# A change to a kernel

A Trainium2 kernel in raw Bass. Each change is traced through the code before it is run; then its result is given, and at the end why.

## The inputs

From the reference program:

~~~python
kernel_name = 'mk_xattn_ffn_d2_seqx_r4_5add20'
~~~

The reference program's inputs, by name, type and shape:

~~~text
x: float32 [4, 512, 256]
ctx_1024: float32 [4, 512, 256]
L0_xattn_W_diff: float32 [256, 256]
L0_xattn_b_diff: float32 [256]
L0_xattn_ln_g: float32 [256]
L0_xattn_ln_b: float32 [256]
L0_xattn_W1: float32 [1024, 256]
L0_xattn_b1: float32 [1024]
L0_xattn_W2: float32 [256, 1024]
L0_xattn_b2: float32 [256]
L0_ffn_W_in: float32 [256, 256]
L0_ffn_b_in: float32 [256]
L0_ffn_W_gate: float32 [256, 8]
L0_ffn_b_gate: float32 [8]
L0_ffn_W1: float32 [8, 256, 1024]
L0_ffn_b1: float32 [8, 1024]
L0_ffn_W2: float32 [8, 1024, 256]
L0_ffn_b2: float32 [8, 256]
L0_ffn_W_out: float32 [256, 256]
L0_ffn_b_out: float32 [256]
L1_xattn_Wq: float32 [256, 256]
L1_xattn_bq: float32 [256]
L1_xattn_Wk: float32 [256, 256]
L1_xattn_bk: float32 [256]
L1_xattn_Wv: float32 [256, 256]
L1_xattn_bv: float32 [256]
L1_xattn_Wo: float32 [256, 256]
L1_xattn_bo: float32 [256]
L1_ffn_w_red: float32 [256, 16]
L1_ffn_wg: float32 [8, 16]
L1_ffn_W1: float32 [8, 256, 512]
L1_ffn_b1: float32 [8, 512]
L1_ffn_W2: float32 [8, 512, 256]
L1_ffn_b2: float32 [8, 256]
~~~

## The kernel

This version passes the check below. Parts that the changes do not touch are left out, as marked.

~~~python
import numpy as np
import concourse.bass as bass
from concourse import mybir
from contextlib import ExitStack
from itertools import islice
F32 = mybir.dt.float32
F32R = mybir.dt.float32r
F16 = mybir.dt.float16
I32 = mybir.dt.int32
U32 = mybir.dt.uint32
ALU = mybir.AluOpType
ACT = mybir.ActivationFunctionType
AX = mybir.AxisListType
NB, TB, P, D = 4, 4, 128, 256
NT = NB * TB
S = 512
E = 8
# ... lines 18 to 23 left out
K = 1024
CH = 1024
# ... lines 26 to 30 left out
LATE = 0, 0, 6, 6
# ... lines 32 to 36 left out
    def wait_ge(self, sem, value):
        if value > self.seen.get(sem.name, 0):
            self.eng.wait_ge(sem, value)
            self.seen[sem.name] = value
class Steps:
    def __init__(self, sem):
        self.sem, self.n, self.last = sem, {}, None
    def up(self, name):
        self.n[name] = self.n.get(name, 0) + 1
        self.last = (self.sem(name), self.n[name])
# ... lines 47 to 50 left out
        self.mm, self.ev, self.before = (full, use), (out, use), (out, use - 1)
class Ring:
    def __init__(self, aps, sem, ids, base, total):
        self.banks = [(aps[i], sem(f"mm_{BANK[i]}"), sem(f"ev_{BANK[i]}")) for i in ids]
        self.base, self.total, self.at = base, total, 0
# ... lines 56 to 61 left out
    def ahead(self):
        n, i = divmod(self.at, len(self.banks))
        return Bank(*self.banks[i], self.base[i] + n + 1)
    def rest(self, w):
        assert self.at == self.total, (self.at, self.total)
        for i, (_, _, out) in enumerate(self.banks):
            w.wait_ge(out, self.base[i] + (self.at + len(self.banks) - 1 - i) // len(self.banks))
def weave(*gens):
    gens = [g for g in gens if g is not None]
    while gens:
        for g in list(gens):
            if next(g, gens) is gens:
                gens.remove(g)
def beside(main, *sides, drain=True):
    due = [0.0] * len(sides)
    for _ in main:
# ... lines 78 to 82 left out
    for side, _ in sides:
        weave(side if drain else None)
def pause(n):
    for _ in range(n):
        yield
def chain(*gens):
    for g in gens:
        yield from g
# ... lines 91 to 94 left out
        self.nc, self.start, self.end, self.at = nc, start, start + length, start
# ... lines 96 to 103 left out
def build(nc, a, out):
    ctx = ExitStack()
    with ctx:
        sems = {}
        def sem(name):
            if name not in sems:
                sems[name] = ctx.enter_context(nc.semaphore("s_" + name))
            return sems[name]
        b0 = nc.sbuf_base + (-nc.sbuf_base) % 64
        PZ = Zone(nc, b0, 40 * K)
        WA = Zone(nc, PZ.end, 20 * K)
        SZ = Zone(nc, WA.end, 19 * K)
        MZ = Zone(nc, SZ.end, 128 * K)
        assert MZ.end <= nc.sbuf_usable_end
        X = PZ("X", 128, NT, D)
        ident, identh = PZ("ident", 128, 128), PZ("identh", 128, 128, dt=F16)
        bc_off = PZ.at
        bc = PZ("bc", 128, 7, D)
        bgate = PZ("bgate", 128, E)
        Win_off = PZ.at
        Win = PZ("Win", 128, 2, D)
        bin_off = PZ.at
        bin_ = PZ("bin_", 128, D)
        Wg = PZ("Wg", 128, 2, E)
        Wout_off = PZ.at
# ... lines 129 to 134 left out
        W1x = [WA(f"W1x_{i}", 128, 2 * H0, dt=F16) for i in range(2)]
        W2x = [WA(f"W2x_{i}", 128, 8 * D, dt=F16) for i in range(2)]
        WdT = WA("WdT", 128, 2, D)
        lng, lnb, bdiff, b2a, bout, bo, bv = (bc[:, i, :] for i in range(7))
        ww, d01 = PZ("ww", 128, 3, NT), PZ("d01", 128, NT)
        tei0 = [PZ(f"tei0_{i}", 1, N0) for i in range(3)]
        iotah, uh, oh = (PZ(n, 128, 128, dt=F16) for n in ("iotah", "uh", "oh"))
        def stats(zone, name, n):
            return zone("st" + name, 128, n, 6), zone("mv" + name, 128, n, 2), zone("ve" + name, 128, n), zone("nt" + name, 128, 4 * n)
        LNZ = Zone(nc, SZ.start + 16 * K, 3 * K)
        lnq, lno = ([stats(LNZ, f"{k}{i}", 4) for i in range(2)] for k in "qo")
        lnx = [stats(LNZ, "x0", 4), stats(LNZ, "x1", 4 * (NB - 1))]
# ... lines 147 to 150 left out
        TZ = Zone(nc, LNZ.at, LNZ.end - LNZ.at)
# ... lines 152 to 160 left out
        vz = Zone(nc, SZ.start, 16 * K)
        VW = [z(f"VW{i}", 128, 4, D + 1) for i, z in enumerate((vz, vz, MZ, MZ))]
        UZ = MZ("UZ", 128, 4, D)
        stage = [MZ.at, MZ.at + 4 * K, MZ.at + 8 * K]
        Q = [MZ(f"Q{i}", 128, 4, D) for i in (1, 2)]
        HT = [MZ("HT0", 128, 2, 2, S, dt=F16)]
        XB = MZ("XB", 128, 4, D)
        Q.insert(0, MZ("Q0", 128, 4, D))
        HT.append(MZ("HT1", 128, 2, 2, S, dt=F16))
        gt_at = MZ.at
        G32 = [MZ(f"G32_{i}", 128, S) for i in range(4)]
        GT = [MZ(f"GT{i}", 128, 2, S, dt=F16) for i in range(8)]
        FZ = Zone(nc, MZ.at, MZ.end - MZ.at)
        gz = Zone(nc, gt_at, 40 * K)
        KVC = [gz(f"KVC{i}", 128, 2, S) for i in range(2)]
# ... lines 176 to 181 stand in the diff
        lnm = [stats(FZ, f"m{i}", 4) for i in range(2)]
        XZ = Zone(nc, SZ.start, 16 * K)
        XN = XZ("XN", 128, 4, D)
        XTH = XZ("XTH", 128, 4, D)
        HL = XZ("HL", 128, 4, 2 * D, dt=F16)
# ... lines 187 to 193 stand in the diff
                n1, n2 = E * 128, E * D
                def blocks(name, n, os):
                    return [nc.alloc_sbuf_tensor_at(f"{name}{L}_{i}", [128, n], F16, offset=o) for i, o in enumerate(os)]
                self.w1h, self.w1l, self.w2 = (
                    blocks(name, n, [o + 2 * n * i for o in os for i in range(k)])
                    for name, n, os, k in zip(("w1h", "w1l", "w2_"), (n1, n1, 2 * n2), starts, (hc, hc, hc // 2)))
                w2 = [t[:, :].rearrange("p (e x n) -> p e x n", x=2, n=D) for t in self.w2]
                self.w2h, self.w2l = ([t[:, :, i, :] for t in w2] for i in range(2))
                k = hc // 4 * 2 + 1
                width, dt = ((2 * D, F16), (2 * D + 2, F32))[L]
                self.xr = [(rows or rings)(f"xr{L}_{i}", 128, width, dt=dt) for i in range(XR[L])]
                self.xt = [rings(f"xt{L}_{i}", 128, 4, TOK, dt=F16) for i in range(2)]
                self.ob = [rings(f"ob{L}_{i}", 128, D) for i in range(3)]
                self.m32 = [rings(f"m32_{L}_{i}", 128, 4, TOK) for i in range(2)]
                self.mh = [rings(f"mh{L}_{i}", 128, 4, TOK, dt=F16) for i in range(k)]
                self.ml = [rings(f"ml{L}_{i}", 128, 4, TOK, dt=F16) for i in range(k)]
                self.rows = nc.dram_tensor(f"rows{L}", (NT * P, width), dt, kind="Internal").ap()
                self.outs = (nc.dram_tensor("outs0", (2 * NT * P + n * TOK, D), F32, kind="Internal").ap() if L == 0
                             else out.rearrange("b s d -> (b s) d"))
        class Split2:
            def __init__(self, *zones):
                self.zones = zones
            def __call__(self, name, *shape, dt=F32):
                n = 2 if dt == F16 else 4
                for s in shape[1:]:
                    n *= s
                z = next(z for z in self.zones if z.at + n + (-n) % 32 <= z.end)
                return z(name, *shape, dt=dt)
        E0 = Experts(0, [[MZ.start + (o + d) * K for d in (0, s)] for o, s in ((0, 32), (16, 32), (64, 32))], 8, N0, ACT.Relu, b1m, b2m0, tei0, Split2(
            Zone(nc, WA.start + 12 * K, 8 * K), Zone(nc, SZ.start, 16 * K)))
        class Routing:
            def __init__(self, L, ns, n, small, big, te, gi, di):
# ... lines 226 to 228 left out
                self.M, self.Mc, self.ms = small(f"M{L}", 128, 4, E, dt=F16), small(f"Mc{L}", 128, E, dt=F16), small(f"ms{L}", 128, E)
# ... lines 230 to 233 left out
                self.sel, self.le, self.V = small(f"sel{L}", 128, n, dt=F16), small(f"le{L}", 128, n, dt=F16), small(f"V{L}", 128, 128, dt=F16)
                self.a1, self.a2, self.a3 = (small(f"a{i}_{L}", 128, n) for i in range(3))
                self.Q, self.R = big(f"Qh{L}", 128, ns * 4, 128, dt=F16), big(f"Rh{L}", 128, ns * 4, 128, dt=F16)
        R0 = Routing(0, 2, N0, FZ, XZ, tei0, gi0, di0)
        GB = [nc.alloc_sbuf_tensor_at(f"GB{b}", [128, 4, 2, D], F32, offset=MZ.start + (32 + 8 * b if b < 2 else 96 + 8 * b) * K) for b in range(NB)]
        cz = Split2(Zone(nc, WA.start, 18 * K), Zone(nc, SZ.start, 16 * K))
        MO = [cz(f"MO{i}", 128, 4, D) for i in range(2)]
        MT = [cz(f"MT{i}", 128, 2, S) for i in range(2)]
        AT = Zone(nc, MZ.start, 128 * K)
# ... lines 243 to 245 left out
        EZ = Split2(Zone(nc, WA.start, 18 * K), Zone(nc, SZ.start, 16 * K))
        EX = [EZ(f"EX{i}", 128, 2, S) for i in range(8)]
        LZ = Zone(nc, bin_off, K)
        ln3 = [stats(LZ, "a0", 4), stats(LZ, "a1", 12)]
        shift = [LZ("shift0", 128, 4), LZ("shift1", 128, 12)]
        MT_off, QHL_off, CX_off = WA.start + 18 * K, AT.at, AT.at + 4 * K
        QHL = [AT("QHL0", 128, 2, S, dt=F32R)]
        CX = AT("CX", 128, 4, D)
        QHL.append(nc.alloc_sbuf_tensor_at("QHL1", [128, 2, S], F32R, offset=AT.at))
        XQ = AT("XQ", 128, 4, D)
        XTR = AT("XTR", 128, 2, S)
        last_zone = AT.at
        MTR = nc.alloc_sbuf_tensor_at("MTR", [128, S], F32R, offset=MT_off)
# ... lines 259 to 261 left out
        OS = [nc.alloc_sbuf_tensor_at(f"OS{i}", [128, S], F32, offset=o) for i, o in enumerate((Win_off, Wout_off))]
        kd = nc.dram_tensor("kd", (NB, 2, 128, 2, S), F32, kind="Internal").ap()
        qd = nc.dram_tensor("qd", (NB, 2, 128, 2, S), F32, kind="Internal").ap()
        md = nc.dram_tensor("md", (NB, NH, S), F32, kind="Internal").ap()
        vd = nc.dram_tensor("vd", (NB, 128, 4, NH, 32), F32, kind="Internal").ap()
        BZ = Zone(nc, bc_off, 5 * K)
# ... lines 268 to 273 left out
        HZ1 = Zone(nc, MZ.start + 16 * K, 16 * K)
        HL1 = HZ1("HL1", 128, 4, 2 * D, dt=F16)
        R1 = Routing(1, 1, N1, HZ1, HZ1, tei1, gi1, di1)
        VA_off = MZ.start + 80 * K
        SR1 = [nc.alloc_sbuf_tensor_at(f"SR1_{i}", [128, CH], F32, offset=VA_off + 4 * K * i) for i in range(2)]
        SR1 += [nc.alloc_sbuf_tensor_at(f"SR1_{i + 2}", [128, CH], F32, offset=last_zone + 4 * K * i) for i in range(4)]
        SR2 = [nc.alloc_sbuf_tensor_at(f"SR2_{i}", [128, CH], F32, offset=VA_off + 4 * K * i) for i in range(4)]
        XT1 = nc.alloc_sbuf_tensor_at("XT1", [128, 2, S], F32, offset=QHL_off)
        XR1 = nc.alloc_sbuf_tensor_at("XR1", [16, S], F32, offset=MT_off)
        EZ1 = Split2(Zone(nc, WA.start, 18 * K), Zone(nc, SZ.start, 16 * K))
        b2m1 = EZ1("b2m1", 128, E * D)
        E1 = Experts(1, [[o, o + 8 * K] for o in (MZ.start + 32 * K, MZ.start + 48 * K)] + [[MZ.start + 64 * K, last_zone]], 4, N1, ACT.Gelu, b1m1, b2m1, tei1, EZ1,
                     rows=Split2(Zone(nc, MZ.start, 16 * K), *EZ1.zones))
# ... lines 287 to 292 left out
        for name, ids, total in (
# ... lines 294 to 298 left out
            for k, i in enumerate(ids):
                uses[BANK[i]] = uses.get(BANK[i], 0) + (total + len(ids) - 1 - k) // len(ids)
        def ring(name):
            return Ring(bank_ap, sem, *ring_of[name])
        def cut(hi, lo, src):
            return [(src[:, c:c + CH], hi[:, c:c + CH], lo[:, c:c + CH]) for c in range(0, hi.shape[1], CH)]
        def blocks(hi, lo, src):
            k = len(hi)
            n = src.shape[1] // (E * k)
            m = CH // n
            sv = src.rearrange("p (e c n) -> p e c n", c=k, n=n)
            if len(hi[0].shape) == 2:
                hi, lo = ([t[:, :].rearrange("p (e n) -> p e n", n=n) for t in x] for x in (hi, lo))
            return [(sv[:, e0:e0 + m, c, :], hi[c][:, e0:e0 + m, :], lo[c][:, e0:e0 + m, :]) for c in range(k) for e0 in range(0, E, m)]
# ... lines 313 to 315 left out
        def entries(engine, table, j, k, top):
            _, found = nc.values_load_multi_w_load_instructions(
# ... lines 318 to 322 left out
        def back_first(xs):
            return xs[len(xs) // 2:] + xs[:len(xs) // 2]
        def turn(n, k):
# ... lines 326 to 335 stand in the diff
                slot = slot_of[tag, i] = ("p" if tag == "p" else "w") + str(turns[i])
                loaded_chunks[slot] = loaded_chunks.get(slot, 0) + 16
                chunk_dma[tag, i] = (sem("d_" + slot), loaded_chunks[slot])
# ... lines 339 to 341 left out
        def lo_token(tag, i=-1):
            return sem("w_lo"), chunk_at[tag] + (i if i >= 0 else len(splits[tag][0]) - 1) + 1
# ... lines 344 to 355 left out
        def nop(*_):
# ... lines 357 to 359 left out
        def order(p):
            p["start"]()
            kvs = chain(*[p["kv"](b) for b in range(NB)])
            h0 = chain(p["pre"](0), p["s_exp"](0))
            p["kv_load"](0)
            next(h0)
            p["kv_load"](1)
            p["loads1"]()
            sp0 = p["split"]("a")
# ... lines 369 to 396 stand in the diff
            for g in mix:
                next(g)
            p["clear"](0)
            weave(mix[0])
            p["norms"]([0])
            beside(chain(*mix[1:]), (p["qprep"](0), QR))
            p["first_loaded"]()
            weave(p["load_v"](0))
            p["clear"](1)
            weave(p["load_v"](1))
            p["norms"]([1, 2, 3])
            m0 = p["maxima"](0)
            beside(islice(m0, 40), (p["qprep"](1), 1.0))
# ... lines 410 to 413 left out
            tails, down = {}, p["split"]("o")
            for b in range(NB):
# ... lines 416 to 420 left out
                beside(p["attend"](b, tails),
                       (chain(tails[b - 1] if b else nothing(), p["load_v"](b + 1) if 1 <= b < NB - 1 else nothing(),
                              p["qprep"](b + 2) if b + 2 < NB else nothing(),
                              chain(p["split"]("n"), islice(down, 1), pause(6), islice(down, 4), pause(4), islice(down, 4)) if last else nothing()), 1.0 if b else 1.3),
                       (gates(range(NB - 1)) if last else chain(nothing() if b else m0, p["maxima"](b + 1, b + 2 if b + 2 < NB else None)),
                        1.1 if b else 1.6))
            p["attend_done"]()
            weave(islice(tails[NB - 1], 8))
            beside(chain(tails[NB - 1], gates([NB - 1])), (down, 0.3), drain=False)
            p["route"](R1)
            ex = p["experts"](E1)
            next(ex)
            weave(down)
            weave(ex)
            p["finish"]()
        def sync_program(sync):
            w = Waits(sync)
            n = {}
            bO, M, S2, s2 = ring("o"), ring("M"), ring("S2"), []
            def load(name, o, i):
                n[name] = n.get(name, 0) + 16
                return sync.dma_start(o, i).then_inc(sem("d_" + name), 16)
# ... lines 443 to 448 left out
            def start_biases():
                load("wa", WdT[:, :, :], a["WdT"])
                for i, name in enumerate(["L0_xattn_ln_g", "L0_xattn_ln_b", "L0_xattn_b_diff", "L0_xattn_b2", "L0_ffn_b_out",
# ... lines 452 to 457 left out
            def loads1():
                load("x1", X[:, 4:8, :], xv[1])
# ... lines 460 to 483 left out
            def split(tag):
                chunks, ring, turns = splits[tag]
                def fetch(i):
# ... lines 487 to 496 stand in the diff
                        w.wait_ge(bO.banks[0][2], bO.base[0] + 4 * NB)
                    if turns[i] in turns[:i]:
                        w.wait_ge(*lo_token(tag, i - 1 - turns[i - 1::-1].index(turns[i])))
# ... lines 500 to 508 stand in the diff
                    fetch(i)
                yield
                for i in range(len(chunks)):
# ... lines 512 to 522 stand in the diff
                for s in range(2):
                    r0 = (s * NT + 4 * b) * P
                    load(f"g{b}", GB[b][:, :, s, :], E0.outs[r0:r0 + S].rearrange("(t p) d -> p t d", p=128))
                yield
                yield from pause(5)
            def qprep(b):
# ... lines 529 to 532 left out
                for c in range(2):
                    w.wait_ge(*M.take().ev)
                    load(f"qw{c}", qd[b].rearrange("q p c n -> p q c n")[:, :, c, :], QHL[c][:, :, :].bitcast(F32))
                    if b == 0 and c == 1:
# ... lines 537 to 539 left out
                        for j in range(2):
                            for g, x in enumerate((0, 0, 1)):
# ... lines 542 to 544 left out
            def load_half(b, half):
                sl = slice(4 * half, 4 * half + 4)
                for c in range(2):
                    w.wait_ge(sem(f"d_kw{c}"), 16 * (b + 1))
                if b >= 2:
                    for k in s2[64 * (b - 2) + 32 * half + 29:64 * (b - 2) + 32 * half + 32]:
                        w.wait_ge(*k.ev)
                sv = kd[b].rearrange("q (j r b) c n -> j q r (b c) n", j=2, r=16)
                for j in range(2):
                    for g, x in enumerate((0, 1, 0)):
                        r0 = 64 * j + 16 * g
                        load(f"ks{b % 2}{half}", KS[b % 2][r0:r0 + 16, sl, :].bitcast(F32), sv[j, x][:, sl])
# ... lines 557 to 571 left out
            def maxima(b, ahead=None):
                for half in range(2):
                    for t in range(4):
                        if ahead is not None and (half, t) == (1, 3):
                            load_half(ahead, 0)
                        for _ in range(4):
# ... lines 578 to 581 left out
                    load("md", md[b][8 * half:8 * half + 8], MTR[0:8, :].bitcast(F32))
                    w.wait_ge(sem("d_md"), n["md"])
                    for j in range(2):
                        load(f"qm{b % 2}{half}", QS[b % 3][64 * j + 48:64 * j + 49, 4 * half:4 * half + 4, :].bitcast(F32),
                             md[b].rearrange("(s j) n -> j s n", j=2)[j:j + 1, 4 * half:4 * half + 4])
# ... lines 587 to 610 left out
            def gate(b):
# ... lines 612 to 620 left out
                for _ in range(2):
# ... lines 622 to 625 left out
            def attend_done():
                w.wait_ge(*lo_token("n"))
                w.wait_ge(bO.banks[0][2], bO.base[0] + 4 * NB)
                load("b2", b2m1[:, :], a["L1_ffn_b2"].rearrange("e d -> (e d)").partition_broadcast(128))
            def finish():
                all_out(w, E1)
            order(dict(start=start, kv_load=kv_load, loads1=loads1, loads2=loads2, pre=pre, s_exp=lambda b: pause(4), rest=lambda b: pause(3 + RP),
# ... lines 633 to 639 stand in the diff
            o, cT, cY, S2, R = ring("o"), ring("cT"), ring("cY"), ring("S2"), ring("R")
            et, lt, placed_at, vw_done, wg_done = {}, {}, {}, {}, {}
            def fill(r, n):
                if n:
                    w.wait_ge(*r.ahead().before)
                    w.wait_ge(sem("idh"), 1)
                for _ in range(n):
                    pe.matmul(r.ahead().ap[:, 0:S], identh[:, :], identh[:, :].unsqueeze(1).to_broadcast([128, 4, 128]), start=True, stop=True)
            def transpose4(r, tiles):
                k = r.take()
                w.wait_ge(*k.before)
                for i, t in enumerate(tiles):
# ... lines 652 to 654 left out
            def pre(b):
                yield from pause(12)
                fill(T, (4, 3, 0, 0)[b])
# ... lines 658 to 676 left out
            def rest(b):
# ... lines 678 to 689 left out
                fill(T, (0, 4, 28, 12)[b])
# ... lines 691 to 694 left out
            def mlp(b):
                w.wait_ge(sem("h_hi"), b + 1)
                w.wait_ge(sem("h_lo"), b + 1)
                w.wait_ge(*lo_token("a", 1))
                for hc in range(8):
# ... lines 700 to 702 left out
                    for n, (wt, i, c) in enumerate(seq):
                        off = c * H0 + hc * 128
# ... lines 705 to 707 left out
                w.wait_ge(*lo_token("a"))
                for t in range(4):
                    k = Y.take()
                    w.wait_ge(*k.before)
                    for hc in range(8):
                        if t == 0 and hc == 6:
                            fill(T, (14, 13, 0, 0)[b])
                        w.wait_ge(sem("g_lo"), 8 * b + hc + 1)
# ... lines 716 to 817 left out
            def place(r, b, y):
                fill(y, ((0, 4, 4, 24), (0, 0, 2, 8))[r.L][b])
# ... lines 820 to 827 left out
            def route(r):
                if r is R1:
                    for x in (S2, o):
                        x.rest(w)
                y = Y if r is R0 else R
# ... lines 833 to 838 left out
                if r is R0:
                    fill(T, 6)
                w.wait_ge(*placed_at[r.L])
                pe.matmul(k2.ap[:, 0:r.n], r.V[:, :], r.sel[:, :], start=True, stop=True).then_inc(k2.full, 1)
            def experts(M):
                L, hc_n = M.L, M.hc
                for x in (T, Sx, Y) if L == 0 else (R, psum_m):
                    x.rest(w)
                eX, eU, eD = ring(f"eX{L}"), ring(f"eU{L}"), ring(f"eD{L}")
                def load(j):
                    if j == 0:
                        fill(eX, (8, 4)[L])
                    k = eX.take()
                    w.wait_ge(*k.before)
                    w.wait_ge(sem("idh"), 1)
                    w.wait_ge(*tile_dma("x", L, j))
                    kh = k.ap.bitcast(F16).rearrange("p (c n) -> p c n", c=8)
                    halves = M.xr[j % XR[0]][:, :] if L == 0 else M.xr[j % XR[1]][:, 0:D].bitcast(F16)
                    for c in range(4):
                        ins = pe.transpose(kh[:, c, :], halves[:, c * 128:(c + 1) * 128], identh[:, :])
                    ins.then_inc(k.full, 1)
                    return k
                def up(j):
                    if j == 0:
                        w.wait_ge(*lo_token("mn"[L]))
                    w.wait_ge(*kx[j].ev)
                    for hc in range(hc_n):
                        if hc % 4 == 0:
                            k = eU.take()
                            w.wait_ge(*k.before)
                        hi, lo = M.w1h[hc::hc_n], M.w1l[hc::hc_n]
                        seq = [(hi[0], 0), (hi[1], 1), (hi[0], 2), (hi[1], 3), (lo[0], 0), (lo[1], 1)]
                        h4 = hc % 4
                        for i, (wt, xc) in enumerate(seq):
                            ins = pe.matmul(k.ap[:, h4 * TOK:(h4 + 1) * TOK], wt[:, bass.ds(regs[j], 128)], M.xt[j % 2][:, xc, :],
                                            start=i == 0, stop=i == 5)
                        if h4 == 3:
                            ins.then_inc(k.full, 1)
# ... lines 877 to 889 stand in the diff
                        if hc == hc_n - 1:
                            ins.then_inc(k.full, 1)
                        yield
# ... lines 893 to 897 left out
                for j in range(M.n + lag):
                    ups = up(j) if j < M.n else nothing()
                    downs = down(j - lag) if j >= lag else nothing()
                    next(ups, None)
                    if L == 0 and j + 2 < M.n:
                        regs[j + 2] = entry(mybir.EngineType.PE, M.te[0], j + 2, (E - 1) * 128)
                    weave(ups, downs)
# ... lines 905 to 908 left out
                if L == 0:
                    for x in (eX, eU, eD):
                        x.rest(w)
            def combine(b):
                yield from pause(3)
                fill(cT, (46, 4, 8, 4)[b])
# ... lines 915 to 927 left out
            def qprep(b):
                yield from pause(5)
                fill(psum_m, (26, 0, 0, 0)[b])
# ... lines 931 to 939 left out
            def maxima(b, ahead=None):
                for half in range(2):
                    w.wait_ge(*q_loaded(b))
                    w.wait_ge(sem(f"d_ks{b % 2}{half}"), 96 * (b // 2 + 1))
                    for t in range(4):
                        for s in range(4 * half, 4 * half + 4):
                            if (b, half, t, s) == (0, 0, 0, 2):
                                fill(o, 24)
                            ks = [psum_m.take() for _ in range(2)]
                            for k in ks:
                                w.wait_ge(*k.before)
                            for j, k in enumerate(ks):
# ... lines 952 to 959 left out
            def attend(b, tails):
# ... lines 961 to 1004 left out
                def tail():
# ... lines 1006 to 1017 left out
                    fill(r, (0, 0, 0, 14)[b])
# ... lines 1019 to 1033 left out
            def gate(b):
                yield from pause(GAP)
                fill(psum_m, (5, 11, 8, 22)[b])
# ... lines 1037 to 1056 left out
                ranks(R1, b, psum_m)
                yield from pause(GAP)
                place(R1, b, psum_m)
                yield from pause(GAP)
# ... lines 1061 to 1067 stand in the diff
            o, cT, S2, R = ring("o"), ring("cT"), ring("S2"), ring("R")
            def bank(x):
                return x[:, 0:S]
            def read_out(r, dst, f=ACT.Copy, view=lambda x: x, **kw):
# ... lines 1072 to 1074 left out
            def pre(b):
                i = b % 2
                nt, sh, at = lnx[b > 0][3], shx[b > 0], 4 * (b - 1) if b else 0
# ... lines 1078 to 1083 left out
                for t in range(4):
                    ins = act.activation(TQ[:, t, :], X[:, 4 * b + t, :], ACT.Tanh, scale=nt[:, at + t:at + t + 1], bias=sh[:, at + t:at + t + 1],
# ... lines 1086 to 1090 left out
                for src, dst, o, done in ((TQ, LQ, 0, "lnq"), (TC, LC, 4, "ln")):
                    for t in range(4):
                        ins = act.activation(dst[:, t, :], src[:, t, :], ACT.Ln, scale=rr8[i][:, 8 + o + t:9 + o + t],
# ... lines 1094 to 1111 left out
            def mlp(b):
                if b == 0:
# ... lines 1114 to 1116 left out
                    w.wait_ge(*lo_token("a"))
                for hc in range(8):
                    k = Sx.take()
                    w.wait_ge(*k.mm)
                    w.wait_ge(sem("g_lo"), max(8 * b + hc - 3, 0))
                    for dst in (G32[hc % 4][:, :], GT[hc][:, 0, :]):
                        ins = act.activation(dst, k.ap, ACT.Gelu, bias=pp[:, 4 + hc:5 + hc], scale=1.0 / WS)
# ... lines 1124 to 1139 left out
                    yield
                Y.skip(4)
                yield from pause(4)
# ... lines 1143 to 1158 stand in the diff
                    yield
            def moe_pre(b):
                yield from pause(MP)
# ... lines 1162 to 1182 left out
            def route(r):
                te_at[r.L] = (Y if r is R0 else R).take().ev
                (Y if r is R0 else R).skip(1)
                if r is R0:
                    w.wait_ge(sem("d01"), 1)
                    act.activation(d01[:, :], d01[:, :], ACT.Exp).then_inc(sem("e01"), 1)
            def experts(M):
                L, hc_n = M.L, M.hc
                eU, eD = ring(f"eU{L}"), ring(f"eD{L}")
# ... lines 1192 to 1195 left out
                for j in range(M.n):
# ... lines 1197 to 1208 left out
                    eD.skip(1)
                if L == 0:
                    eD.rest(w)
# ... lines 1212 to 1224 left out
            def qprep(b):
                w.wait_ge(sem("ln3"), 2 if b else 1)
                w.wait_ge(sem("d_qw1"), 16 * b)
                at = 4 * (b - 1) if b else 0
# ... lines 1229 to 1242 left out
            def maxima(b, ahead=None):
                for half in range(2):
                    for _ in range(16):
# ... lines 1246 to 1282 left out
            def gate(b):
# ... lines 1284 to 1303 left out
                for _ in range(2):
                    psum_m.skip(1)
                    yield from pause(GAP)
# ... lines 1307 to 1313 stand in the diff
            cY, R = ring("cY"), ring("R")
            def rsqrt(x, n, tmp, parts=128):
                y, i1, t1, hv = (tmp[0:parts, k * n:(k + 1) * n] for k in range(4))
# ... lines 1317 to 1321 left out
                for _ in range(3):
# ... lines 1323 to 1328 left out
            def ln_sums(tiles, of, at=0, ready=None):
                for i, t in enumerate(tiles):
                    if ready:
                        w.wait_ge(*ready[i])
                    ins = v.bn_stats(of[0][:, at + i, :], t)
# ... lines 1334 to 1352 left out
            def start():
# ... lines 1354 to 1359 left out
                v.memset(R0.Mc[:, :], 0.0)
# ... lines 1361 to 1443 left out
            def mlp(b):
                q = Q[b % 3]
                for hc in range(8):
# ... lines 1447 to 1464 left out
                ins.then_inc(*c.up("x1"))
# ... lines 1466 to 1484 left out
                    yield
            def split(tag):
                chunks, bufs, turns = splits[tag]
# ... lines 1488 to 1495 stand in the diff
            def moe_pre(b):
                sc = ln_stats([X[:, 4 * b + t, :] for t in range(4)], lnm[b % 2], [(sem("x1"), b + 1)] * 4)
                w.wait_ge(sem("x_lo0"), b)
# ... lines 1499 to 1518 left out
                onehot(R0, idxu[:, 4 * b:4 * b + 4, :])
# ... lines 1520 to 1526 left out
                place(R0, b, Y)
                yield from pause(3)
                if b < NB - 1:
                    placed(R0, b, Y)
# ... lines 1531 to 1565 left out
            def onehot(r, idx):
# ... lines 1567 to 1574 left out
                ins.then_inc(*c.up("v"))
                w.wait_ge(*c.last)
                if ns == 2:
                    v.tensor_tensor(r.M[:, :, :], r.O[:, 0], r.O[:, 1], ALU.add).then_inc(*c.up(f"onehot{r.L}"))
# ... lines 1579 to 1584 stand in the diff
                for s in range(ns):
                    ins = v.tensor_tensor(r.tmp[:, s], r.O[:, s], ranks, ALU.mult)
                if not last:
                    ins.then_inc(k.out, 1)
# ... lines 1589 to 1635 left out
            def route(r):
# ... lines 1637 to 1648 left out
                hc = E0.hc if L == 0 else E1.hc
# ... lines 1650 to 1659 left out
                if L == 0:
                    v.tensor_tensor(d01[:, :], top[:, :, 1], top[:, :, 0], ALU.subtract).then_inc(*c.up("d01"))
                    w.wait_ge(sem("e01"), 1)
                    v.tensor_scalar(ww[:, 2, :], d01[:, :], 1.0, None, ALU.add, ALU.bypass).then_inc(*c.up("v"))
# ... lines 1664 to 1666 left out
                    v.tensor_tensor(ww[:, 1, :], d01[:, :], ww[:, 0, :], ALU.mult).then_inc(*c.up("ww"))
            def experts(M):
                L, hc_n = M.L, M.hc
                eX, eU, eD = ring(f"eX{L}"), ring(f"eU{L}"), ring(f"eD{L}")
                w.wait_ge(*c.last)
                def load(j):
                    k = eX.take()
                    w.wait_ge(*k.mm)
                    v.tensor_copy(M.xt[j % 2][:, :, :], k.ap.bitcast(F16)[:, 0:4 * TOK].rearrange("p (c n) -> p c n", c=4)).then_inc(k.out, 1)
# ... lines 1676 to 1762 left out
            def maxima(b, ahead=None):
                mx = MXB[b % 2]
                for half in range(2):
# ... lines 1766 to 1775 left out
                    w.wait_ge(sem("d_md"), 16 * (2 * b + half))
# ... lines 1777 to 1832 left out
            def gate(b):
# ... lines 1834 to 1855 left out
                bt = slice(4 * b, 4 * b + 4)
# ... lines 1857 to 1869 left out
                    placed(R1, b, psum_m)
                yield from pause(GAP)
            order(dict(start=start, kv_load=nop, loads1=nop, loads2=nop, pre=pre, s_exp=s_exp, rest=rest, mlp=mlp, kv=kv, split=split,
# ... lines 1873 to 1879 stand in the diff
            vw_done = {}
            def pre(b):
                yield from pause(9)
                w.wait_ge(sem("ln"), b + 1)
                for c in range(2):
                    cols = slice(c * 128, (c + 1) * 128)
# ... lines 1886 to 1915 left out
            def mlp(b):
                for hc in range(8):
                    w.wait_ge(*Sx.take().ev)
                    pool.tensor_tensor(GT[hc][:, 1, :], G32[hc % 4][:, :], GT[hc][:, 0, :], ALU.subtract).then_inc(sem("g_lo"), 1)
                    yield
                for _ in range(4):
# ... lines 1922 to 1924 left out
            def kv(b):
# ... lines 1926 to 1930 left out
                for _ in range(4):
# ... lines 1932 to 1934 left out
                for _ in range(4):
# ... lines 1936 to 1940 left out
            def moe_pre(b):
# ... lines 1942 to 1950 left out
                pool.dma_start(E0.rows[b * S:b * S + S].rearrange("(t p) d -> p t d", p=128), HL[:, :, :]).then_inc(sem("d_hl0"), 16)
# ... lines 1952 to 1955 left out
            def experts(M):
                L, r = M.L, (R0, R1)[M.L]
                eX, eD = ring(f"eX{L}"), ring(f"eD{L}")
# ... lines 1959 to 1964 left out
                def store(j):
                    w.wait_ge(*eD.take().ev if L == 0 else (sem("done"), j + 1))
# ... lines 1967 to 1978 left out
                ahead = (4, 6)[L]
                for j in range(ahead):
# ... lines 1981 to 1983 left out
                for j in range(M.n):
                    if j + ahead < M.n:
                        fetch(j + ahead)
# ... lines 1987 to 1993 left out
            def qprep(b):
# ... lines 1995 to 2007 left out
                for j in range(2):
                    for g, x in enumerate((0, 0, 1)):
# ... lines 2010 to 2019 left out
                pool.dma_start(E1.rows[b * S:b * S + S, 0:D].rearrange("(t p) d -> p t d", p=128), HL1[:, :, :].bitcast(F32)).then_inc(sem("d_hl1"), 16)
                yield from pause(4 * GAP + 2)
            order(dict(start=nop, kv_load=nop, loads1=nop, loads2=nop, pre=pre, s_exp=s_exp, rest=rest, mlp=mlp, kv=kv, split=skip_split,
# ... lines 2023 to 2029 stand in the diff
        block.scalar(scalar_program)
        block.vector(vector_program)
        block.tensor(tensor_program)
def layouts(v):
# ... lines 2034 to 2062 left out
    d["w2m0"] = c(v["L0_ffn_W2"].reshape(8, 8, 128, D).transpose(2, 0, 1, 3).reshape(128, -1))
# ... lines 2064 to 2073 left out
def kernel(**inputs):
# ... lines 2075 to 2078 left out
    aps = {n: nc.dram_tensor("in_" + n, x.shape, mybir.dt.from_np(x.dtype), kind="ExternalInput").ap()
           for n, x in arrays.items()}
    out = nc.dram_tensor("out_0", (NB, S, D), F32, kind="ExternalOutput").ap()
# ... lines 2082 to 2084 left out
~~~

## The check

Each version is built for the chip and then run in the instruction-level simulator with its race detector on. The run must end, and the outputs must be finite and agree with the reference within bounds. A version can fail by a data race, a semaphore race, a deadlock, NaN or inf, wrong values, a read of memory that it has not written, or a refusal by the build. The simulator fills memory that was never written with NaN and refuses most reads of bytes that still belong to an earlier tile. The race detector takes semaphore waits and drains, with what follows from them, as order. Queue order serves between TensorE's matmuls and transposes, except in the row-tile case below; on another engine it does not order a compute instruction's write after an earlier compute instruction's read, whatever the distance. It also counts as data races, when nothing orders them, two engines on one PSUM bank and 32-partition quadrant, reads included; two matmuls from different row tiles of one tiling mode into one bank and quadrant; and two Pool instructions in which different Q7 cores both read or both write the same 16 partitions, the cores being counted from each operand's start partition. A wait on an engine's compute instruction covers its earlier compute instructions. Most reads of SBUF or PSUM bytes last written under another tensor's name are refused, padding included.

## Change 1, to the kernel above

~~~diff
--- before.py
+++ after.py
@@ -176,6 +176,7 @@
         KHL = [gz(f"KHL{i}", 128, 2, S, dt=F32R) for i in range(2)]
         VAB = gz("VAB", 128, 4, NH, 32)
         SR0 = [gz(f"SR0_{i}", 128, CH) for i in range(3)]
+        SR_off = FZ.at
         SR = [FZ(f"SR{i}", 128, CH) for i in range(3)]
         SRS = [nc.alloc_sbuf_tensor_at(f"SRs{i}", [128, CH], F32, offset=o) for i, o in enumerate(stage)]
         lgz, top, idxu = FZ("lgz", 128, NT, E), FZ("top", 128, NT, 8), FZ("idxu", 128, NT, 8)
@@ -187,7 +188,8 @@
         gt = Zone(nc, SZ.start + 9 * K, 3 * K)
         WT, BT = gt("WT", 128, 4, 128), gt("BT", 128, 2, 128)
         b2m0 = nc.alloc_sbuf_tensor_at("b2m0", [128, E * D], F32, offset=WA.start)
-        SRW = [nc.alloc_sbuf_tensor_at(f"SRW{i}", [128, CH], F32, offset=WA.start + 4 * i * K) for i in range(3)]
+        PH = [nc.alloc_sbuf_tensor_at(f"PH{i}", [128, 4, 2, D], F16, offset=o) for i, o in enumerate((SR_off + 8 * K, SZ.start + 12 * K))]
+        w2_parked = nc.dram_tensor("w2_parked", (8, 128, 2 * E * D), F16, kind="Internal").ap()
         class Experts:
             def __init__(self, L, starts, hc, n, func, b1, b2, te, rings, rows=None):
                 self.L, self.hc, self.n, self.func, self.b1, self.b2, self.te = L, hc, n, func, b1, b2, te
@@ -326,10 +328,11 @@
             return [i % k for i in range(n)]
         splits = dict(a=(cut(*W1x, a["W1T"].rearrange("p c n -> p (c n)")) + cut(*W2x, a["W2T"].rearrange("p c n -> p (c n)")), SR0, turn(4, 3)),
                       m=(blocks(E0.w1h, E0.w1l, a["w1m0"]), SR + SRS, turn(8, 3) + [3, 4, 5, 0, 1, 2, 5, 0]),
-                      p=(blocks(E0.w2h, E0.w2l, a["w2m0"]), SRW + SR, [4, 5, 3, 0, 1, 2, 4, 5, 3, 0, 1, 2, 0, 1, 2, 0]),
+                      p=([(src, PH[i % 2][:, :, 0, :], PH[i % 2][:, :, 1, :]) for i, (src, _, _) in enumerate(blocks(E0.w2h, E0.w2l, a["w2m0"]))],
+                         SR[0:2], turn(16, 2)),
                       n=(blocks(E1.w1h, E1.w1l, a["w1m1"]), SR1, [2, 3, 4, 5, 0, 1, 2, 3]), o=(back_first(blocks(E1.w2h, E1.w2l, a["w2m1"])), SR2, [0, 1, 0, 1, 2, 3, 0, 1]))
         chunk_dma, chunk_at, slot_of, loaded_chunks, split_chunks = {}, {}, {}, {}, 0
-        for tag in "ampno":
+        for tag in "apmno":
             chunks, _, turns = splits[tag]
             chunk_at[tag] = split_chunks
             for i in range(len(chunks)):
@@ -369,28 +372,30 @@
             next(sp0)
             p["loads2"]()
             beside(h0, (kvs, 1.0), drain=False)
-            sp1 = p["split"]("m")
+            sp1, parks = p["split"]("m"), p["split"]("p")
             pres = chain(*[p["moe_pre"](b) for b in range(NB - 1)])
             last = p["moe_pre"](NB - 1)
             for b in range(NB):
-                if b == 2:
+                if b == 1:
+                    next(parks)
+                if b == 3:
                     next(sp1)
                 weave(chain(p["pre"](b + 1), p["s_exp"](b + 1)) if b + 1 < NB else None, p["rest"](b),
                       p["mlp"](b - 1) if b else kvs, None if b else sp0, chain(pause(LATE[b]), islice(pres, PRES[b])),
-                      chain(pause(LATE[b]), islice(sp1, 16)) if b == 3 else None)
+                      (islice(parks, 20), parks, chain(pause(LATE[b]), islice(sp1, 16)))[b - 1] if b else None)
                 if b == 0:
                     p["tables"]()
                 if b == 1:
                     p["gate_weights"]()
-            sp1 = chain(sp1, p["split"]("p"))
             m3 = p["mlp"](NB - 1)
             beside(islice(m3, 8), (pres, 1.0), drain=False)
             beside(m3, (pres, 2.0), (sp1, 2.0), drain=False)
             beside(last, (pres, 1.0), (islice(sp1, 16), 1.14), drain=False)
+            weave(sp1)
+            p["w2_loads"]()
             p["route"](R0)
             ex = p["experts"](E0)
             next(ex)
-            weave(sp1)
             weave(ex)
             p["combine_begin"]()
             mix = [p["combine"](b) for b in range(NB)]
@@ -487,10 +492,6 @@
                     if tag == "m" and i == 8:
                         w.wait_ge(sem("h_lo"), NB)
                         w.wait_ge(sem("x1"), NB - 1)
-                    if tag == "p" and i < 3:
-                        w.wait_ge(*lo_token("m", (12, 13, 15)[i]))
-                    if tag == "p" and i == 3:
-                        w.wait_ge(sem("x1"), NB)
                     if tag == "n" and i == 4:
                         w.wait_ge(bO.banks[0][2], bO.base[0] + 4 * (NB - 1))
                     if tag == "o" and i == 4:
@@ -500,9 +501,13 @@
                     src = chunks[i][0]
                     buf = ring[turns[i]][:, :]
                     load(slot_of[tag, i], shaped(buf, src), src)
-                ahead = 3 if tag in "mp" else 2 if tag == "o" else len(ring)
+                ahead = 3 if tag == "m" else 2 if tag == "o" else len(ring)
+                if tag == "p":
+                    w.wait_ge(*lo_token("a"))
                 if tag == "m":
-                    w.wait_ge(sem("x1"), 1)
+                    w.wait_ge(*lo_token("p"))
+                    for i in range(2):
+                        w.wait_ge(sem(f"d_park{i}"), 16 * 8)
                 if tag == "o":
                     w.wait_ge(*lo_token("n"))
                 for i in range(ahead):
@@ -512,11 +517,23 @@
                     yield
                     if i + ahead < len(chunks):
                         fetch(i + ahead)
-                    yield
+                    if tag == "p":
+                        w.wait_ge(*lo_token("p", i))
+                        half = slice(i % 2 * 4 * 2 * D, (i % 2 + 1) * 4 * 2 * D)
+                        load(f"park{i % 2}", w2_parked[i // 2][:, half].rearrange("p (e x n) -> p e x n", x=2, n=D), PH[i % 2][:, :, :, :])
+                    yield
+            def w2_loads():
+                w.wait_ge(sem("x1"), NB)
+                for hc in (2, 3, 4, 5, 0, 1, 6, 7):
+                    if hc == 0:
+                        w.wait_ge(*lo_token("m"))
+                    if hc == 7:
+                        w.wait_ge(sem("d01"), 1)
+                    load("w2", E0.w2[hc][:, :], w2_parked[hc])
             def experts(M):
                 yield
                 if M.L == 0:
-                    w.wait_ge(*lo_token("p"))
+                    w.wait_ge(sem("x1"), NB)
                     load("b2", b2m0[:, :], a["L0_ffn_b2"].rearrange("e d -> (e d)").partition_broadcast(128))
             def combine(b):
                 all_out(w, E0)
@@ -633,7 +650,7 @@
                        mlp=lambda b: pause(13), kv=kv, split=split, moe_pre=lambda b: pause(MP + 9), tables=nop, gate_weights=nop,
                        route=nop, experts=experts, combine_begin=nop, combine=combine, first_loaded=first_loaded, clear=clear, norms=nop, qprep=qprep, load_half=load_half,
                        load_v=load_v, maxima=maxima, attend_loads=attend_loads, attend=attend, wg_norm=lambda: M.skip(1), gate=gate,
-                       attend_done=attend_done, finish=finish))
+                       attend_done=attend_done, w2_loads=w2_loads, finish=finish))
         def tensor_program(pe):
             w = Waits(pe)
             T, Sx, Y, psum_m = ring("T"), ring("S"), ring("Y"), ring("M")
@@ -877,13 +894,15 @@
                         yield
                 def down(j):
                     if j == 0:
-                        fill(eD, (24, 0)[L])
-                        w.wait_ge(*lo_token("po"[L]))
+                        if L:
+                            w.wait_ge(*lo_token("o"))
                     k = eD.take()
                     w.wait_ge(*k.before)
                     for hc in range(hc_n):
                         x = j * (hc_n // 4) + hc // 4
                         w.wait_ge(sem(f"mid{L}"), x + 1)
+                        if L == 0:
+                            w.wait_ge(sem("d_w2"), 16 * (8 if hc == 7 else 7))
                         h, l = M.mh[x % len(M.mh)][:, hc % 4, :], M.ml[x % len(M.ml)][:, hc % 4, :]
                         pe.matmul(k.ap, h, M.w2[hc][:, bass.ds(regs[j] * 4, 2 * D)], start=hc == 0, stop=False)
                         ins = pe.matmul(k.ap[:, 0:D], l, M.w2[hc][:, bass.ds(regs[j] * 4, D)], start=False, stop=hc == hc_n - 1)
@@ -1061,7 +1080,7 @@
             order(dict(start=nop, kv_load=nop, loads1=nop, loads2=nop, pre=pre, s_exp=s_exp, rest=rest, mlp=mlp, kv=kv, split=skip_split,
                        moe_pre=moe_pre, tables=tables, gate_weights=gate_weights, route=route, experts=experts, combine_begin=nop, combine=combine, first_loaded=nop, clear=nop, norms=nop, qprep=qprep, load_half=nop,
                        load_v=lambda b: pause(1), maxima=maxima, attend_loads=nop, attend=attend, wg_norm=wg_norm, gate=gate,
-                       attend_done=nop, finish=nop))
+                       attend_done=nop, w2_loads=nop, finish=nop))
         def scalar_program(act):
             w = Waits(act)
             T, Sx, Y, psum_m = ring("T"), ring("S"), ring("Y"), ring("M")
@@ -1143,16 +1162,12 @@
             def split(tag):
                 chunks, bufs, turns = splits[tag]
                 yield
-                if tag == "p":
-                    w.wait_ge(*lo_token("m"))
                 for i, (_, hi, _) in enumerate(chunks):
-                    if tag == "p" and i == 3:
-                        w.wait_ge(sem("x1"), NB)
+                    if tag == "p" and i >= 2:
+                        w.wait_ge(sem(f"d_park{i % 2}"), 16 * (i // 2))
                     if tag == "m" and i == 8:
                         w.wait_ge(sem("z"), NB)
                         w.wait_ge(sem("h_lo"), NB)
-                    if tag == "p" and i == 12:
-                        w.wait_ge(*lo_token("p", 8))
                     w.wait_ge(*chunk_dma[tag, i])
                     act.activation(hi, shaped(bufs[turns[i]][:, :], hi), ACT.Copy, scale=WS).then_inc(sem("w_hi"), 1)
                     yield
@@ -1307,7 +1322,7 @@
             order(dict(start=nop, kv_load=nop, loads1=nop, loads2=nop, pre=pre, s_exp=s_exp, rest=rest, mlp=mlp, kv=kv, split=split,
                        moe_pre=moe_pre, tables=tables, gate_weights=lambda: Y.skip(1), route=route, experts=experts, combine_begin=nop, combine=combine, first_loaded=nop, clear=nop, norms=nop, qprep=qprep, load_half=nop,
                        load_v=lambda b: pause(1), maxima=maxima, attend_loads=nop, attend=attend, wg_norm=lambda: psum_m.skip(1), gate=gate,
-                       attend_done=nop, finish=nop))
+                       attend_done=nop, w2_loads=nop, finish=nop))
         def vector_program(v):
             w, c = Waits(v), Steps(sem)
             T, Sx, Y, psum_m = ring("T"), ring("S"), ring("Y"), ring("M")
@@ -1488,8 +1503,6 @@
                 yield
                 for i, (_, hi, lo) in enumerate(chunks):
                     yield
-                    if tag == "p":
-                        w.wait_ge(*c.last)
                     w.wait_ge(*hi_token(tag, i))
                     v.scalar_tensor_tensor(out=lo, in0=shaped(bufs[turns[i]][:, :], hi), scalar=WS, in1=hi, op0=ALU.mult, op1=ALU.subtract).then_inc(*c.up("w_lo"))
                     yield
@@ -1579,6 +1592,8 @@
                 else:
                     v.tensor_copy(r.M[:, :, :], r.O[:, 0]).then_inc(*c.up(f"onehot{r.L}"))
             def place(r, b, y):
+                if r is R0 and b == 0:
+                    w.wait_ge(sem("d_park1"), 16 * 8)
                 k, ns, last = y.take(), r.ns, b == NB - 1
                 ranks = k.ap[:, 0:4 * E].rearrange("p (t e) -> p t e", e=E)
                 w.wait_ge(*k.mm)
@@ -1873,7 +1888,7 @@
                        moe_pre=moe_pre, tables=tables, gate_weights=gate_weights, route=route, experts=experts,
                        combine_begin=combine_begin, combine=combine, first_loaded=nop, clear=nop, norms=norms, qprep=qprep, load_half=nop,
                        load_v=lambda b: pause(1), maxima=maxima, attend_loads=nop, attend=attend, wg_norm=wg_norm, gate=gate,
-                       attend_done=nop, finish=nop))
+                       attend_done=nop, w2_loads=nop, finish=nop))
         def pool_program(pool):
             w = Waits(pool)
             Sx, Y = ring("S"), ring("Y")
@@ -2023,7 +2038,7 @@
                        moe_pre=moe_pre, tables=lambda: Y.skip(1), gate_weights=lambda: Y.skip(1), route=lambda r: Y.skip(2) if r is R0 else None, experts=experts,
                        combine_begin=nop, combine=lambda b: pause(6), first_loaded=nop, clear=nop, norms=nop, qprep=qprep, load_half=nop,
                        load_v=lambda b: pause(1), maxima=lambda b, ahead=None: pause(66), attend_loads=nop, attend=attend, wg_norm=nop, gate=gate,
-                       attend_done=nop, finish=nop))
+                       attend_done=nop, w2_loads=nop, finish=nop))
         block = ctx.enter_context(nc.Block())
         block.sync(sync_program)
         block.gpsimd(pool_program)
~~~

### Trace

1. Hunks in order.
- `SR_off = FZ.at` records where SR starts; SR itself (3 x 4 KiB) is unchanged.
- SRW is dropped. `PH` adds two [128,4,2,D] F16 tensors, at `SR_off + 8*K` and `SZ.start + 12*K`. `w2_parked` is DRAM, (8,128,4096) F16.
- `splits["p"]` now writes the PH halves from SR[0:2], 16 chunks, and the tag order becomes "apmno".
- `order` runs `parks` in the b = 1, 2, 3 weaves. `sp1` starts at b = 3 and is drained before `w2_loads` and `route`.
- Sync: the waits of p are removed, p/m prologue waits and park stores are added, `w2_loads` is new, and b2's wait becomes `x1 >= NB`.
- PE `down`: the `lo_token("p")` wait and the fill go for L0, and `d_w2` waits come.
- Act, vector: p waits change. Vector `place` gains a `d_park1` wait. Each program's dict gains `w2_loads`.

2. Sizes. One PH is 4*2*256*2 = 4096 bytes. PH0 covers SR_off+8K to +12K, which is SR[2]. PH1 covers SZ.start+12K to +16K. XZ is 16K: XN 4K, XTH 4K, HL 4*512*2 = 4K, so PH1 takes the last 4K of XZ. The area `gt` = SZ.start+9K, 3K long, ends at 12K, so WT and BT do not meet PH1. No zone grows.

3. Shapes. `blocks(w2h, w2l, src)`: k = 8, n = 16384/(8*8) = 256, m = 1024/256 = 4, giving 8*2 = 16 chunks of src [128,4,256]. PH[..][:, :, 0, :] is [128,4,256], so the pair fits. Chunk i is c = i//2, e0 = 4*(i%2). The park goes to `w2_parked[i // 2]`, half = (i%2)*2048 to (i%2+1)*2048, rearranged (e x n) with x=2, n=256, e=4. E0.w2[hc] is [128, 2*n2] = [128,4096], viewed (e x n) with e = 8, so columns e*512 + x*256 + n match. Layout and values agree.

4. Does `shaped` cover the staging? `shaped(buf, src)` is left out; it already served p chunks of the same src shape and is called with `hi` of shape [128,4,256].

5. Token numbering. `chunk_at` now puts a at 0-3, p at 4-19, m at 20-35. w_hi and w_lo count in issue order, so act and vector must issue all p before any m. In `order`, b=1 islice(parks,20), b=2 parks whole (weave drains it), b=3 islice(sp1,16). The order is a, p, m provided sp0 finishes in b=0: the weave there drains sp0. It holds for every engine program, since all run the same order.

6. Slot counts: the loaded_chunks slot for p is "p"+turn, others "w"+turn; p therefore uses d_p0, d_p1 with 16 per chunk, 8 each. a uses w0..w2 and m w0..w5; the order change leaves those keys unaffected, as p never shared them. d_p0/d_p1 loads: fetch(i+2) goes after lo_token("p", i) by `turns[i] in turns[:i]`: i-1-turns[i-1::-1].index(turns[i]). For i=2, turns[1::-1] = [1,0], index of 0 is 1, giving 2-1-1 = 0: right. Each slot has one load in flight.

7. Sync p loop, i=0: yield, fetch(2) waits lo_token p 0, then the wait and the park store of PH[0], yield. Last, i=15: no fetch, waits lo 15, stores PH[1]. Eight parks per semaphore: 128 each. The wait covers lo; is hi done? Vector waits `hi_token(tag,i)` before lo, so it follows. Reuse: act at i=2 waits `d_park0 >= 16*1`, i=15 waits `d_park1 >= 16*7`; both match parks i-2. Only one park per semaphore is in flight, because park i+2 needs lo i+2, which needs hi i+2, which waits for park i. The vector's lo write into PH follows that through hi_token. That closes WAR for the parks.

8. Is the deadlock shape clean? Sync fetch(i+2) precedes park i, and waits only lo i. Act i+2 waits park i. Vector i+1 needs only act i+1. No cycle.

9. First writes of PH and SR. p's prologue on sync waits `lo_token("a")`, all a splits done. SR[0:2] lie in FZ, from gt_at + G32 (8K) + GT (16K). `gz` starts at gt_at, 40K: KVC 8K, KHL 8K, VAB 8K, SR0 12K. FZ starts at gt_at+24K, exactly after VAB: 8+8+8 = 24K (VAB: 4*NH*32*4 = 4K if NH is 8; then 20K). With `md` (NB, NH, S) and vd (NB,128,4,NH,32), `load("md", md[b][8 * half:8 * half + 8])` needs NH = 16, and VAB = 4*16*32*4 = 8K. GT: 2*512*2 = 2K each, 16K; G32 is 2K each, 8K. So FZ.at is gt_at+24K and SR coincides with SR0: SR[0..2] = SR0[0..2]. PH0 = SR0[2]. The a waits matter: lo_token("a") means all four splits are done with SR0. Act's write of PH0 chunk 0 waits chunk_dma p 0, which follows lo_token("a"). Covered, act's reads included since lo comes after hi.

10. PH1 at SZ.start+12K. Who uses it before? SZ.start, 16K: vz holds VW0, VW1 (4*257*4 = 4112 each), and lines 147-160 are partly left out. `gt` at 9K to 12K is adjacent. b=0 `tables`/`gate_weights` at b==1 use WT/BT below 12K. XZ's own 12K-16K: `R0 = Routing(0, 2, N0, FZ, XZ, ...)` puts `big` Qh0 and Rh0 from XZ: XZ.at after HL is 12K; Qh is 8*128*2 = 2K, Rh 2K, ending at exactly 16K. So PH1 is R0.Q and R0.R. They are written from `place`; the vector's place for b=0 waits `d_park1 >= 128`, all parks of PH1 having read it. Other writers of Q/R on another engine would be in left-out lines; the visible wait sits in place, first, before the writes.

11. Does that wait block the vector while park progress needs it? `pres` places occur through islice(pres, PRES[b]); PRES is left out, LATE = 0,0,6,6. If place(R0,0) falls in the b=2 weave while parks are unfinished, vector would stall waiting for the last park, which needs vector lo 15 later in its own stream. The vector's split has 2 yields per chunk plus one, 33 nexts; the prologue takes 1, b=1 takes 20, and b=2 then needs about 13. moe_pre has MP-type pauses, behind LATE 6. PRES is unseen, so the position cannot be computed; place waits on PE work of ranks, which comes after layer norm, transposes and gate.

12. Does moe_pre(0) run in b=2? It needs x1 >= 1, from mlp(0), which runs in the b=1 weave. So b=2 is its earliest stage, behind 6 pauses, with MP pauses. The place is deep in the generator; parks' remaining 13 steps end early. Plausibly ordered.

13. SR[2]/PH0 is also used by m: ring SR + SRS, turn 2. m's prologue waits lo p and both parks at 128, so SR[0..2] are free. m at b==3 `next(sp1)` blocks sync until all parks, which are already issued by b=2's drain. SRS at stage: stage is at MZ.at after UZ, which is Q's space [stage = first 12K: Q1 4K, Q2 4K, HT0 4K]. Q[1] here is "Q1", HT0 is used by mlp(0), mlp(2). HT0 is at stage[2]. Turns 3-5 are used only from i=8, after `h_lo >= NB` and `x1 >= NB-1`, which covers mlp(2). No gap there.

14. w2 addresses: w2[hc] sits at MZ.start + (64 + 8*hc)K, 64K to 128K. The absolute place of FZ depends on left-out MZ lines. Loads 2-5 wait x1 >= 4; loads 0 and 1 wait for lo m, as do 6 and 7 by queue position; 7 also waits d01. The vector's d01 instruction reads `top`, and a wait on it covers the vector's earlier work. Nothing printed contradicts these waits.

15. DRAM read-after-write: `w2_parked` is read by w2_loads. Sync waited d_park0 and d_park1 at 128 in m's prologue, earlier on the same queue. Closed.

16. b2m0 at WA.start, 8K: the SRW chunks there are gone, and `x1 >= NB` covers W1x/W2x, last read by mlp(3). Closed.

17. The d_w2 semaphore. Eight loads each add 16, total 128. PE waits `16 * (8 if hc == 7 else 7)`, so 112 for hc 0-6. Is the value 112 reachable only by the first seven? Sync issues 2,3,4,5,0,1,6, waits only `d01`, then issues 7; no wait on d_w2 lies between. DMA 7 may be in flight while DMA 6 or an earlier one still lacks increments. The Trainium skill's DMA page states that completion is not FIFO per issuing engine and that two DMAs in flight sharing a semaphore let a wait pass early: an HWDGE load even posts 16 - k at once, and separate engines finish independently. Sum 112 can be 6*16 + 16, with one block wanting. Does d01 order it? d01 comes from vector routing arithmetic, which reads no w2 block, so it does not.

18. Could another wait before PE's down(0) close it? The removed `lo_token("p")` stood there; now only `mid0` waits precede, from the up path, unrelated to w2 loads. Elsewhere waits on multi-DMA groups take the full count (96 for ks). So the 112 wait can be met by different increments, and PE may then read an unlanded block.

19. Weighing: the layout, parks, tokens and staging reuse trace clean. Left-out tenants of PH1 and PRES remain unknown. The fault found is certain in structure on every schedule: a partial-count wait on a semaphore with eight unordered DMA increments. A semaphore race is the forecast, with a data race on a w2 block as its consequence.

Verdict before the run: it fails with a semaphore race (chance of passing: 17 in 100).

### Result

The version failed with a semaphore race.

~~~text
SemaphoreRace: SP (I-540) increments semaphore 102:s_d_w2 from 64 to 80 and is not ordered after Activation (I-1892)'s wait for it >= 64, which can be met by SP (I-534) (incremented it to 64) and also by this update: on hardware the wait may pass after either.
~~~

## Trying a fix

The message names a fault that step 17 does not hold: two users share the name `d_w2`. Slots outside p are called `"w" + str(turns[i])`, so turn 2 already counts on `d_w2`: a's chunk 2 and m's chunks 2, 5 and 13 bring it to 64. Activation's wait for 64 is the one before m's chunk 13. I-534 makes that count; I-540, the first load of `load("w2", ...)`, raises 64 to 80, and nothing orders it after that wait. The 128 extra would also spoil n's and o's counts for slot w2, and the 64 already there would let PE pass 112 early. The repair needs a name of its own. Step 17's partial count is a second slip on that semaphore, so block 7 gets a separate one and both waits take full totals.

~~~diff
--- before.py
+++ after.py
@@ -530,5 +530,5 @@
                     if hc == 7:
                         w.wait_ge(sem("d01"), 1)
-                    load("w2", E0.w2[hc][:, :], w2_parked[hc])
+                    load(f"w2_parked{hc // 7}", E0.w2[hc][:, :], w2_parked[hc])
             def experts(M):
                 yield
@@ -903,5 +903,5 @@
                         w.wait_ge(sem(f"mid{L}"), x + 1)
                         if L == 0:
-                            w.wait_ge(sem("d_w2"), 16 * (8 if hc == 7 else 7))
+                            w.wait_ge(sem(f"d_w2_parked{hc // 7}"), 16 * (1 if hc == 7 else 7))
                         h, l = M.mh[x % len(M.mh)][:, hc % 4, :], M.ml[x % len(M.ml)][:, hc % 4, :]
                         pe.matmul(k.ap, h, M.w2[hc][:, bass.ds(regs[j] * 4, 2 * D)], start=hc == 0, stop=False)
~~~

Slot w2 keeps `d_w2` to itself, so its counts agree with `loaded_chunks` again. Blocks 0 to 6 total 112 on one semaphore and block 7 totals 16 on the other, so neither PE wait can be met by a later load. Two semaphores are added, while p gave up its slots p2 to p5 and two park semaphores came. What remains is a second fault behind this one: left-out tenants of PH1 or of the w2 blocks. Chance of passing: 77 in 100.

The patched version passed the check.

The run confirms that new names and full totals, 112 and 16, clear the report; it does not show that the split was needed, since no run tried the renaming alone, and the patched version was not run on a chip. The patch cures the fault: it adds no wait and gives up neither an overlap nor a part of the change. Another prefix for the staging slots would also have parted the names. The try's "What remains is a second fault" named only a possibility: the run reported none.

## Why change 1 failed

By the race detector's rule, an increment that a wait did not count must be ordered after that wait, or after the increments it counted. The block load was ordered after neither.

Before the change staging had those counts to itself: p's slots carried another prefix, and `fetch` reused a slot within a tag only after `lo_token` of its last chunk.

A chip is harmed: a block load's increments could stand in for the chunk's.

The trace in hindsight. Right outcome, but by a wrong cause. Step 17 decided it, on PE's partial count; the reported wait is Activation's.

Step 17 is false in taking "total 128" for the semaphore's value: the eight loads add 128, but it already holds 64, so it stands at 192 after them. "Sum 112 can be 6*16 + 16" is false too: 112 is 64 + 3*16, three blocks' worth. Step 6 listed w0 to w5 for a and m, yet the new `d_w2` was never matched to it. Step 18's "now only `mid0` waits precede" passes over `lo_token("m")` in `up(0)`, which covers no block load. Step 19 repeats step 17's error in "eight unordered DMA increments", and its "staging reuse trace clean" is false: the staging loads increment the same semaphore. Step 1 is false in "runs `parks` in the b = 1, 2, 3 weaves": `parks` runs at b = 1 and 2, and b = 3 runs `sp1`, as step 5 says.

The partial-count hazard of step 17 would remain under a fresh shared name; the message does not name it and no run tried it alone. The patched version removes it by splitting.

The pass leaves the doubts of steps 10, 11 and 14 without a reported fault; those rested on left-out lines, as did step 9's NH, inferred.

To carry over. When a change adds a DMA with a named semaphore, expand every generated name (here `"w" + str(turns[i])`) and see whether the new name is among them, and with what starting count. Then, for each wait on that semaphore, check that every increment it does not count is ordered after the wait or after the increments it counts; a name of its own and a wait for the full count are the simple way to get there.
